# A change to a kernel

A Trainium2 kernel in raw Bass. Each change is traced through the code before it is run; then its result is given, and at the end why.

## The inputs

The reference program's inputs, by name, type and shape:

~~~text
x: float32 [12500, 64]
src: int32 [200000]
dst: int32 [200000]
edge_attr_2: float32 [200000, 2]
edge_type_8: int32 [200000]
L0_gnn_W1: float32 [9, 64, 64]
L0_gnn_root1: float32 [64, 64]
L0_gnn_b1: float32 [64]
L0_gnn_W2: float32 [9, 64, 64]
L0_gnn_root2: float32 [64, 64]
L0_gnn_b2: float32 [64]
L1_gnn_W1: float32 [8, 64, 64]
L1_gnn_root1: float32 [64, 64]
L1_gnn_b1: float32 [64]
L1_gnn_W2: float32 [8, 64, 64]
L1_gnn_root2: float32 [64, 64]
L1_gnn_b2: float32 [64]
~~~

## The kernel

This version passes the check below.

~~~python
from contextlib import ExitStack
import concourse.bass as bass
from concourse import mybir
FP32 = mybir.dt.float32
INT32 = mybir.dt.int32
ALU = mybir.AluOpType
ACT = mybir.ActivationFunctionType
AX = mybir.AxisListType
NODES, EDGES, D = 12500, 200000, 64
P = 128
WINDOW = 128
ROWS = -(-NODES // P)
NODES_UP = ROWS * P
GROUP = 14
CHUNK = 2
CHUNKS = GROUP // CHUNK
GROUPS = -(-EDGES // (P * GROUP))
PAIRS = GROUPS // 2 - 1
TAIL = -(-EDGES // P) - (GROUPS - 1) * GROUP
TILES = GROUPS * GROUP
ACC_ROWS = NODES_UP + WINDOW
SPLINE_K, RELATIONS = 9, 8
LAYER_K = [SPLINE_K, SPLINE_K, RELATIONS, RELATIONS]
LAYERS = len(LAYER_K)
LAST_N = 1 << 17
MAX_PASSES = -(-(NODES + 1) // WINDOW)
PARTS = [(0, 24), (24, 48), (48, 72), (72, ROWS)]
LONGEST = max(b - a for a, b in PARTS)
BATCH = 8
BATCHES = -(-ROWS // BATCH)
EPS = 1e-5
MUL, ADD, SUB, MAX = ALU.mult, ALU.add, ALU.subtract, ALU.max
BANK = 512
SPLITS = {SPLINE_K: 2, RELATIONS: 1}
assert GROUPS % 2 == 0 and GROUP % CHUNK == 0
def gnn_kernel(nc, x, src, dst, attr, etype, weights, roots, biases, out):
    ctx = ExitStack()
    with ctx:
        def sb(name, shape, dt=FP32):
            return ctx.enter_context(nc.sbuf_tensor(name, shape, dt))
        def sem(name):
            return ctx.enter_context(nc.semaphore(name))
        table = {l: nc.dram_tensor(f"table{l}", (NODES_UP, D), FP32, kind="Internal").ap() for l in (0, 2)}
        acc = [nc.dram_tensor(f"acc{l}", (ACC_ROWS, D), FP32, kind="Internal").ap() for l in range(LAYERS - 1)]
        acc.append(out)
        xres = sb("xres", [P, ROWS, D])
        h = sb("h", [P, ROWS, D])
        basis = sb("basis", [P, 2, TILES, 3])
        rel = sb("rel", [P, TILES])
        srcs = sb("srcs", [P, TILES + 2 * GROUP], INT32)
        relation = sb("relation", [P, TILES])
        rows = sb("rows", [P, 2, GROUP, D])
        index = sb("index", [P, 2, GROUP], INT32)
        coef = sb("coef", [P, GROUP, SPLINE_K])
        relq = sb("relq", [P, GROUP])
        S = sb("S", [P, GROUP, WINDOW])
        M = sb("M", [P, GROUP, SPLINE_K * D])
        A_sb = sb("A_sb", [P, SPLINE_K * D])
        AT_sb = sb("AT_sb", [P, 5, P])
        acc_in = sb("acc_in", [P, D])
        acc_sum = sb("acc_sum", [P, D])
        acc_init = sb("acc_init", [P, ROWS, D])
        flat = M[:, :, :].rearrange("p t n -> p (t n)")
        attr_sb = flat[:, 0:2 * TILES].rearrange("p (a t) -> p a t", a=2)
        etype_sb = flat[:, 2 * TILES:3 * TILES].bitcast(INT32)
        squares = [flat[:, 3 * TILES + i * LONGEST * D:3 * TILES + (i + 1) * LONGEST * D] for i in range(2)]
        dst_sb = acc_init[:, :, :].rearrange("p r f -> p (r f)")[:, 0:TILES].bitcast(INT32)
        hT_sb = sb("hT_sb", [P, 2, 4 * P])
        W_sb = [sb(f"W{l}", [P, 5, D]) for l in range(LAYERS)]
        root_sb = [sb(f"root{l}", [P, 2 * D]) for l in range(LAYERS)]
        bias_sb = [sb(f"bias{l}", [P, D]) for l in range(LAYERS)]
        ident = sb("ident", [P, P])
        node_i = sb("node_i", [P, WINDOW], INT32)
        node = sb("node", [P, WINDOW])
        eps = sb("eps", [P, 1])
        zeros = sb("zeros", [P, D])
        least = sb("least", [P, 2, GROUPS])
        ends = sb("ends", [GROUPS, 2])
        ends_wide = sb("ends_wide", [GROUPS, 2, P])
        ends_i = sb("ends_i", [1, 2, GROUPS], INT32)
        span = sb("span", [1, GROUPS])
        tab = sb("tab", [1, GROUPS, 2], INT32)
        mean = sb("mean", [P, ROWS])
        var = sb("var", [P, ROWS])
        std = sb("std", [P, ROWS])
        A = ctx.enter_context(nc.psum_tensor("A", [P, 2, 1024], FP32))
        AT = ctx.enter_context(nc.psum_tensor("AT", [P, 2, 512], FP32))
        O = ctx.enter_context(nc.psum_tensor("O", [P, 2, 512], FP32))
        s_x = [sem(f"s_x{i}") for i in range(len(PARTS))]
        s_acc_back = [sem(f"s_acc_back{i}") for i in range(len(PARTS))]
        s_edges = [sem(f"s_edges_{n}") for n in ("src", "dst", "attr", "type")]
        s_weights = sem("s_weights")
        s_root_zero = sem("s_root_zero")
        s_const = sem("s_const")
        s_pool = sem("s_pool")
        s_node = sem("s_node")
        s_v = sem("s_v")
        s_basis_square = sem("s_basis_square")
        s_basis_linear = sem("s_basis_linear")
        s_basis = sem("s_basis")
        s_mean = sem("s_mean")
        s_centred = sem("s_centred")
        s_squares = sem("s_squares")
        s_var = sem("s_var")
        s_std = sem("s_std")
        s_h = sem("s_h")
        s_table = sem("s_table")
        s_finished = sem("s_finished")
        s_hT = sem("s_hT")
        s_hT_sb = sem("s_hT_sb")
        s_root = sem("s_root")
        s_init = sem("s_init")
        s_init_bias = sem("s_init_bias")
        s_acc_init = sem("s_acc_init")
        s_tab_min = sem("s_tab_min")
        s_tab_T = sem("s_tab_T")
        s_tab_ends = sem("s_tab_ends")
        s_tab_wide = sem("s_tab_wide")
        s_tab = sem("s_tab")
        s_index = sem("s_index")
        s_gathered = [[sem(f"s_gathered{a}_{c}") for c in range(CHUNKS)] for a in range(2)]
        s_rel = sem("s_rel")
        s_coef = sem("s_coef")
        s_vec_chunk = sem("s_vec_chunk")
        s_chunk_free = sem("s_chunk_free")
        s_A_sb = sem("s_A_sb")
        s_AT = sem("s_AT")
        s_AT_sb = sem("s_AT_sb")
        s_O = sem("s_O")
        s_sum = sem("s_sum")
        s_acc_load = sem("s_acc_load")
        s_acc_store = sem("s_acc_store")
        block = ctx.enter_context(nc.Block())
        def node_view(dram, a, b):
            return dram[0:NODES_UP, :].rearrange("(p r) f -> p r f", r=ROWS)[:, a:b, :]
        def wide(v, n):
            return v.unsqueeze(2).to_broadcast([P, v.shape[1], n])
        def tiles_of(c, last):
            return range(c * CHUNK, min((c + 1) * CHUNK, TAIL if last else GROUP))
        def chunks_of(last):
            return -(-TAIL // CHUNK) if last else CHUNKS
        def chunk_steps(c, last):
            return CHUNKS - c if c == chunks_of(last) - 1 else 1
        def gathered(l, side, c, pair, last=False):
            per_layer = PAIRS * CHUNK + len(tiles_of(c, side == 1))
            return pair * (16 * CHUNK) + 16 * (l * per_layer + len(tiles_of(c, last)))
        def counter(eng, name):
            reg = eng.alloc_register(name)
            eng.reg_mov(reg, 0)
            return reg
        @block.sync
        def _(eng):
            eng.dma_start(dst_sb, dst).then_inc(s_edges[1], 16)
            for i, (a, b) in enumerate(PARTS):
                eng.dma_start(xres[:, a:b, :], node_view(x, a, b)).then_inc(s_x[i], 16)
                if i == 0:
                    eng.dma_start(attr_sb, attr).then_inc(s_edges[2], 16)
            eng.dma_start(etype_sb, etype).then_inc(s_edges[3], 16)
            eng.dma_start(srcs[:, 0:TILES], src).then_inc(s_edges[0], 16)
            eng.dma_start(srcs[:, TILES:], src[:, 0:2 * GROUP]).then_inc(s_edges[0], 16)
            eng.dma_start(acc_in[:, :], x[0:P, :]).then_inc(s_acc_load, 16)
            passes = counter(eng, "sync_passes")
            first_row = counter(eng, "sync_first_row")
            stores = counter(eng, "sync_stores")
            sums = counter(eng, "sync_sums")
            for l in range(LAYERS):
                if l in table:
                    for i, (a, b) in enumerate(PARTS):
                        eng.wait_ge(s_h, len(PARTS) * (l // 2) + i + 1)
                        eng.dma_start(node_view(table[l], a, b), h[:, a:b, :]).then_inc(s_table, 16)
                eng.wait_ge(s_init, BATCHES * (l + 1))
                eng.dma_start(node_view(acc[l], 0, ROWS), acc_init[:, :, :]).then_inc(s_acc_init, 16)
                eng.dma_start(acc[l][NODES_UP:ACC_ROWS, :], zeros[:, :]).then_inc(s_acc_store, 16)
                eng.wait_ge(s_acc_init, 16 * (l + 1))
                if l == 0:
                    eng.wait_ge(s_tab, 1)
                with eng.Fori(0, GROUPS) as g:
                    start = eng.value_load(tab[0:1, bass.ds(g, 1), 0:1].rearrange("p a b -> p (a b)"),
                                           min_val=0, max_val=NODES)
                    count = eng.value_load(tab[0:1, bass.ds(g, 1), 1:2].rearrange("p a b -> p (a b)"),
                                           min_val=1, max_val=MAX_PASSES)
                    eng.reg_mov(first_row, start)
                    with eng.Fori(0, count):
                        n = eng.snap(passes, min_val=0, max_val=LAST_N)
                        window = acc[l][bass.ds(eng.snap(first_row, min_val=0, max_val=NODES), WINDOW), :]
                        eng.reg_mov(stores, n * 16 + 16 * (l + 1))
                        eng.reg_mov(sums, n + (l + 2))
                        eng.wait_ge(s_acc_store, stores)
                        eng.wait_ge(s_sum, sums)
                        eng.dma_start(acc_in[:, :], window).then_inc(s_acc_load, 16)
                        eng.wait_ge(s_sum, n + (l + 3))
                        eng.dma_start(window, acc_sum[:, :]).then_inc(s_acc_store, 16)
                        eng.reg_add(passes, passes, 1)
                        eng.reg_add(first_row, first_row, WINDOW)
                n = eng.snap(passes, min_val=0, max_val=LAST_N)
                eng.reg_mov(stores, n * 16 + 16 * (l + 1))
                eng.wait_ge(s_acc_store, stores)
                eng.sem_inc(s_finished, 1)
                if l == LAYERS - 1:
                    break
                eng.wait_ge(s_table, 16 * len(PARTS) * (l // 2 + 1))
                eng.wait_ge(s_root, BATCHES * (l + 1))
                for i, (a, b) in enumerate(PARTS):
                    eng.dma_start(h[:, a:b, :], node_view(acc[l], a, b)).then_inc(s_acc_back[i], 16)
        @block.gpsimd
        def _(eng):
            eng.memset(ident[:, :], 0.0).then_inc(s_pool, 1)
            eng.wait_ge(s_pool, 1)
            eng.affine_select(out=ident[:, :], in_=ident[:, :], compare_op=ALU.not_equal, fill=1.0,
                              base=0, pattern=[[-1, P]], channel_multiplier=1).then_inc(s_const, 1)
            eng.iota(node_i[:, :], pattern=[[1, WINDOW]], base=0, channel_multiplier=0).then_inc(s_const, 1)
            eng.wait_ge(s_basis_square, 2)
            eng.tensor_tensor(basis[:, :, :, 1], attr_sb, basis[:, :, :, 1], SUB).then_inc(s_basis_linear, 1)
            eng.tensor_tensor(basis[:, :, :, 0], basis[:, :, :, 2], attr_sb, SUB).then_inc(s_basis_linear, 1)
            groups = counter(eng, "gpsimd_groups")
            for l in range(LAYERS):
                if l == 2:
                    for i, (a, b) in enumerate(PARTS):
                        eng.wait_ge(s_mean, i + 1)
                        eng.tensor_tensor(h[:, a:b, :], xres[:, a:b, :], wide(mean[:, a:b], D), SUB)\
                           .then_inc(s_centred, 1)
                if l in table:
                    source = table[l]
                    eng.wait_ge(s_table, 16 * len(PARTS) * (l // 2 + 1))
                else:
                    source = acc[l - 1]
                    eng.wait_ge(s_finished, l)
                def gather(side, number=None, last=False):
                    if number is None:
                        group = eng.snap(groups, min_val=0, max_val=LAYERS * GROUPS)
                        eng.wait_ge(s_index, group + 1)
                        eng.reg_add(groups, groups, 1)
                    else:
                        eng.wait_ge(s_index, number + 1)
                    for c in range(chunks_of(last)):
                        for t in tiles_of(c, last):
                            eng.indirect_dma_start(
                                rows[:, side, t, :], None, source,
                                bass.IndirectOffsetOnAxis(ap=index[:, side, t:t + 1], axis=0),
                            ).then_inc(s_gathered[side][c], 16)
                with eng.Fori(0, PAIRS):
                    gather(0)
                    gather(1)
                gather(0, (l + 1) * GROUPS - 2)
                gather(1, (l + 1) * GROUPS - 1, last=True)
                eng.reg_add(groups, groups, 2)
        @block.scalar
        def _(eng):
            eng.wait_ge(s_root_zero, 1)
            for l in range(LAYERS):
                full, rest = divmod(LAYER_K[l] * D, P)
                eng.dma_start(root_sb[l][0:D, 0:D], roots[l]).then_inc(s_weights, 16)
                eng.dma_start(root_sb[l][D:P, D:2 * D], roots[l]).then_inc(s_weights, 16)
                eng.dma_start(bias_sb[l][:, :], biases[l].rearrange("(a f) -> a f", a=1).to_broadcast([P, D]))\
                   .then_inc(s_weights, 16)
                eng.dma_start(W_sb[l][:, 0:full, :],
                              weights[l][0:full * P, :].rearrange("(c p) f -> p c f", p=P)).then_inc(s_weights, 16)
                if rest:
                    eng.dma_start(W_sb[l][0:rest, full, :], weights[l][full * P:, :]).then_inc(s_weights, 16)
            def norm(done):
                for i, (a, b) in enumerate(PARTS):
                    count = len(PARTS) * done + i
                    eng.wait_ge(s_centred, count + 1)
                    if count >= 2:
                        eng.wait_ge(s_var, count - 1)
                    eng.activation(squares[i % 2][:, 0:(b - a) * D], h[:, a:b, :].rearrange("p r f -> p (r f)"),
                                   ACT.Square).then_inc(s_squares, 1)
                    if i:
                        deviation(done, i - 1)
                deviation(done, len(PARTS) - 1)
            def deviation(done, i):
                a, b = PARTS[i]
                eng.wait_ge(s_var, len(PARTS) * done + i + 1)
                eng.activation(std[:, a:b], var[:, a:b], ACT.Sqrt, bias=eps[:, 0:1], scale=1.0 / D)                   .then_inc(s_std, 1)
            def evacuate_A(l, n):
                eng.wait_ge(s_chunk_free, n * CHUNKS + CHUNKS)
                eng.wait_ge(s_AT, n + (l + 1))
                banks, width = SPLITS[LAYER_K[l]], LAYER_K[l] * D
                eng.activation(A_sb[:, 0:width].rearrange("p (b n) -> p b n", b=banks),
                               A[:, bass.ds((n + 1) % 2, 1), 0:banks * BANK]
                               .rearrange("p a (b n) -> p (a b) n", b=banks)[:, :, 0:width // banks],
                               ACT.Copy).then_inc(s_A_sb, 1)
            def evacuate_AT(l, n):
                full, rest = divmod(LAYER_K[l] * D, P)
                eng.wait_ge(s_AT, n + (l + 2))
                eng.wait_ge(s_O, n + (l + 1))
                last = eng.activation(AT_sb[:, 0:full, :].rearrange("p c n -> p (c n)"),
                                      AT[:, 0, 0:full * P], ACT.Copy)
                if rest:
                    last = eng.activation(AT_sb[0:rest, full, :], AT[0:rest, 1, 0:P], ACT.Copy)
                last.then_inc(s_AT_sb, 1)
            eng.wait_ge(s_node, 1)
            eng.sem_inc(s_A_sb, 1)
            eng.sem_inc(s_AT_sb, 1)
            eng.wait_ge(s_edges[2], 16)
            eng.activation(basis[:, :, :, 1], attr_sb, ACT.Square).then_inc(s_basis_square, 1)
            eng.wait_ge(s_basis_square, 1)
            eng.activation(basis[:, :, :, 2], basis[:, :, :, 1], ACT.Copy, scale=0.5).then_inc(s_basis_square, 1)
            passes = counter(eng, "scalar_passes")
            for l in range(LAYERS):
                if l in table:
                    norm(l // 2)
                if l == 0:
                    eng.wait_ge(s_basis_linear, 2)
                    eng.activation(basis[:, :, :, 0:2], basis[:, :, :, 0:2], ACT.Copy, bias=0.5).then_inc(s_basis, 1)
                    eng.wait_ge(s_edges[3], 16)
                    eng.activation(relation[:, :], etype_sb, ACT.Copy).then_inc(s_basis, 1)
                for b in range(BATCHES):
                    eng.wait_ge(s_hT, l * BATCHES + b + 1)
                    if b >= 2:
                        eng.wait_ge(s_root, l * BATCHES + b - 1)
                    w = min(BATCH, ROWS - b * BATCH) * D
                    eng.activation(hT_sb[:, b % 2, 0:w], AT[:, b % 2, 0:w], ACT.Relu).then_inc(s_hT_sb, 1)
                if l == 0:
                    eng.wait_ge(s_tab, 1)
                with eng.Fori(0, GROUPS) as g:
                    count = eng.value_load(tab[0:1, bass.ds(g, 1), 1:2].rearrange("p a b -> p (a b)"),
                                           min_val=1, max_val=MAX_PASSES)
                    with eng.Fori(0, count):
                        n = eng.snap(passes, min_val=0, max_val=LAST_N)
                        evacuate_A(l, n)
                        evacuate_AT(l, n)
                        eng.reg_add(passes, passes, 1)
                n = eng.snap(passes, min_val=0, max_val=LAST_N)
                evacuate_A(l, n)
                evacuate_AT(l, n)
        @block.tensor
        def _(eng):
            eng.wait_ge(s_const, 2)
            eng.wait_ge(s_node, 1)
            def transpose_batch(l, b):
                part = next(i for i, (lo, hi) in enumerate(PARTS) if b * BATCH < hi)
                if l in table:
                    eng.wait_ge(s_h, len(PARTS) * (l // 2) + part + 1)
                else:
                    eng.wait_ge(s_acc_back[part], 16 * l)
                if b >= 2:
                    eng.wait_ge(s_hT_sb, l * BATCHES + b - 1)
                n = min(BATCH, ROWS - b * BATCH) // 2
                for t in range(n):
                    r = b * BATCH + 2 * t
                    last = eng.transpose(AT[:, b % 2, t * P:(t + 1) * P],
                                         h[:, r:r + 2, :].rearrange("p r f -> p (r f)"), ident[:, :])
                last.then_inc(s_hT, 1)
            def root_batch(l, b):
                eng.wait_ge(s_hT_sb, l * BATCHES + b + 1)
                if b >= 2:
                    eng.wait_ge(s_init, l * BATCHES + b - 1)
                n = min(BATCH, ROWS - b * BATCH) // 2
                for t in range(n):
                    last = eng.matmul(O[:, b % 2, t * 2 * D:(t + 1) * 2 * D], hT_sb[:, b % 2, t * P:(t + 1) * P],
                                      root_sb[l][:, :], start=True, stop=True)
                last.then_inc(s_root, 1)
            def group_tables():
                eng.wait_ge(s_tab_min, 1)
                for i in range(2):
                    last = eng.transpose(AT[0:GROUPS, 0, i * P:(i + 1) * P], least[:, i, :], ident[:, :])
                last.then_inc(s_tab_T, 1)
                eng.wait_ge(s_tab_ends, 1)
                for i in range(2):
                    last = eng.matmul(O[:, 0, i * P:i * P + GROUPS], ends_wide[:, i, :], ident[0:GROUPS, 0:GROUPS],
                                      start=True, stop=True)
                last.then_inc(s_tab_wide, 1)
            def transpose_A(l, n):
                full, rest = divmod(LAYER_K[l] * D, P)
                eng.wait_ge(s_A_sb, n + (l + 2))
                eng.wait_ge(s_AT_sb, n + (l + 1))
                for c in range(full):
                    last = eng.transpose(AT[:, 0, c * P:(c + 1) * P], A_sb[:, c * P:(c + 1) * P], ident[:, :])
                if rest:
                    last = eng.transpose(AT[0:rest, 1, 0:P], A_sb[:, full * P:full * P + rest], ident[:, :])
                last.then_inc(s_AT, 1)
            def project(l, n):
                full, rest = divmod(LAYER_K[l] * D, P)
                eng.wait_ge(s_AT_sb, n + (l + 2))
                eng.wait_ge(s_sum, n + (l + 1))
                for c in range(full):
                    last = eng.matmul(O[:, 0, 0:D], AT_sb[:, c, :], W_sb[l][:, c, :],
                                      start=(c == 0), stop=(c == full - 1 and not rest))
                if rest:
                    last = eng.matmul(O[:, 0, 0:D], AT_sb[0:rest, full, :], W_sb[l][0:rest, full, :],
                                      start=False, stop=True)
                last.then_inc(s_O, 1)
            passes = counter(eng, "tensor_passes")
            for l in range(LAYERS):
                if l == 0:
                    group_tables()
                    eng.wait_ge(s_tab, 1)
                    eng.wait_ge(s_weights, 16 * sum(4 + (k * D % P > 0) for k in LAYER_K))
                    eng.sem_inc(s_chunk_free, CHUNKS)
                    eng.sem_inc(s_AT, 1)
                    eng.sem_inc(s_O, 1)
                transpose_batch(l, 0)
                for b in range(BATCHES):
                    if b + 1 < BATCHES:
                        transpose_batch(l, b + 1)
                    root_batch(l, b)
                banks, width = SPLITS[LAYER_K[l]], LAYER_K[l] * D // SPLITS[LAYER_K[l]]
                def group(g, last=False):
                    count = eng.value_load(tab[0:1, bass.ds(g, 1), 1:2].rearrange("p a b -> p (a b)"),
                                           min_val=1, max_val=MAX_PASSES)
                    with eng.Fori(0, count):
                        n = eng.snap(passes, min_val=0, max_val=LAST_N)
                        buf = eng.snap(n % 2, min_val=0, max_val=1)
                        eng.wait_ge(s_A_sb, n + (l + 1))
                        for c in range(chunks_of(last)):
                            eng.wait_ge(s_vec_chunk, n * CHUNKS + (c + chunk_steps(c, last)))
                            for t in tiles_of(c, last):
                                for i in range(banks):
                                    done = eng.matmul(A[:, bass.ds(buf, 1), i * BANK:i * BANK + width]
                                                      .rearrange("p a n -> p (a n)"),
                                                      S[:, t, :], M[:, t, i * width:(i + 1) * width],
                                                      start=(t == 0), stop=(t == (TAIL if last else GROUP) - 1))
                            done.then_inc(s_chunk_free, chunk_steps(c, last))
                            if c == 1:
                                transpose_A(l, n)
                            if c == 3:
                                project(l, n)
                        eng.reg_add(passes, passes, 1)
                with eng.Fori(0, GROUPS - 1) as g:
                    group(g)
                group(GROUPS - 1, last=True)
                n = eng.snap(passes, min_val=0, max_val=LAST_N)
                transpose_A(l, n)
                project(l, n)
        @block.vector
        def _(eng):
            steps = [0]
            def step(ins):
                steps[0] += 1
                ins.then_inc(s_v, 1)
            def settled():
                eng.wait_ge(s_v, steps[0])
            for l in range(LAYERS):
                step(eng.memset(root_sb[l][:, :], 0.0))
            settled()
            eng.memset(eps[:, :], EPS).then_inc(s_root_zero, 1)
            eng.memset(zeros[:, :], 0.0)
            eng.memset(A[:, :, :], 0.0).then_inc(s_node, 1)
            eng.wait_ge(s_const, 2)
            step(eng.tensor_copy(node[:, :], node_i[:, :]))
            eng.sem_inc(s_sum, 1)
            eng.sem_inc(s_rel, 1)
            def norm(done):
                for i, (a, b) in enumerate(PARTS):
                    if not done:
                        eng.wait_ge(s_x[i], 16)
                    else:
                        eng.wait_ge(s_acc_back[i], 16 * 2)
                        step(eng.scalar_tensor_tensor(out=xres[:, a:b, :], in0=h[:, a:b, :], scalar=0.0,
                                                      in1=xres[:, a:b, :], op0=MAX, op1=ADD))
                    settled()
                    step(eng.tensor_reduce(mean[:, a:b], xres[:, a:b, :], AX.X, ADD))
                    settled()
                    if done:
                        eng.tensor_scalar(mean[:, a:b], mean[:, a:b], 1.0 / D, None, MUL).then_inc(s_mean, 1)
                    else:
                        step(eng.tensor_scalar(mean[:, a:b], mean[:, a:b], 1.0 / D, None, MUL))
                        settled()
                        eng.tensor_tensor(h[:, a:b, :], xres[:, a:b, :], wide(mean[:, a:b], D), SUB)\
                           .then_inc(s_centred, 1)
                    if i:
                        variance(done, i - 1)
                    if i > 1:
                        scaled(done, i - 2)
                variance(done, len(PARTS) - 1)
                scaled(done, len(PARTS) - 2)
                scaled(done, len(PARTS) - 1)
            def variance(done, i):
                a, b = PARTS[i]
                eng.wait_ge(s_squares, len(PARTS) * done + i + 1)
                eng.tensor_reduce(var[:, a:b], squares[i % 2][:, 0:(b - a) * D].rearrange("p (r f) -> p r f", f=D),
                                  AX.X, ADD).then_inc(s_var, 1)
            def scaled(done, i):
                a, b = PARTS[i]
                eng.wait_ge(s_std, len(PARTS) * done + i + 1)
                step(eng.reciprocal(std[:, a:b], std[:, a:b]))
                settled()
                eng.scalar_tensor_tensor(out=h[:, a:b, :], in0=h[:, a:b, :], scalar=0.0,
                                         in1=wide(std[:, a:b], D), op0=MAX, op1=MUL).then_inc(s_h, 1)
            def group_tables():
                eng.wait_ge(s_edges[1], 16)
                step(eng.tensor_copy(rel[:, :], dst_sb))
                settled()
                by_group = rel[:, :].rearrange("p (g t) -> p g t", t=GROUP)
                step(eng.tensor_reduce(least[:, 0, :], by_group, AX.X, ALU.min))
                eng.tensor_reduce(least[:, 1, :], by_group, AX.X, MAX).then_inc(s_tab_min, 1)
                eng.wait_ge(s_tab_T, 1)
                step(eng.tensor_reduce(ends[:, 0:1], AT[0:GROUPS, 0, 0:P], AX.X, ALU.min))
                step(eng.tensor_reduce(ends[:, 1:2], AT[0:GROUPS, 0, P:2 * P], AX.X, MAX))
                settled()
                eng.tensor_copy(ends_wide[:, :, :], ends[:, :].unsqueeze(2).to_broadcast([GROUPS, 2, P]))\
                   .then_inc(s_tab_ends, 1)
                eng.wait_ge(s_tab_wide, 1)
                step(eng.tensor_tensor(by_group, by_group,
                                       O[:, 0, 0:GROUPS].unsqueeze(2).to_broadcast([P, GROUPS, GROUP]), SUB))
                step(eng.tensor_copy(ends_i[0:1, :, :],
                                     O[0:1, 0, 0:2 * P].rearrange("p (a g) -> p a g", a=2)[:, :, 0:GROUPS]))
                settled()
                step(eng.tensor_tensor(ends_i[0:1, 1, :], ends_i[0:1, 1, :], ends_i[0:1, 0, :], SUB))
                step(eng.tensor_copy(tab[0:1, :, 0], ends_i[0:1, 0, :]))
                settled()
                step(eng.tensor_scalar(ends_i[0:1, 1, :], ends_i[0:1, 1, :], WINDOW.bit_length() - 1, None,
                                       ALU.arith_shift_right))
                settled()
                step(eng.tensor_scalar(span[0:1, :], ends_i[0:1, 1, :], 1.0, None, ADD))
                settled()
                eng.tensor_copy(tab[0:1, :, 1], span[0:1, :]).then_inc(s_tab, 1)
            def group_coef(l, tile0):
                if LAYER_K[l] == SPLINE_K:
                    return eng.tensor_tensor(
                        coef[:, :, :].rearrange("p t (i j) -> p t i j", j=3),
                        basis[:, 0, bass.ds(tile0, GROUP), :].unsqueeze(3).to_broadcast([P, GROUP, 3, 3]),
                        basis[:, 1, bass.ds(tile0, GROUP), :].unsqueeze(2).to_broadcast([P, GROUP, 3, 3]), MUL)
                return eng.tensor_tensor(
                    coef[:, :, 0:RELATIONS],
                    relation[:, bass.ds(tile0, GROUP)].unsqueeze(2).to_broadcast([P, GROUP, RELATIONS]),
                    node[:, 0:RELATIONS].unsqueeze(1).to_broadcast([P, GROUP, RELATIONS]), ALU.is_equal)
            def flush(l, n):
                eng.wait_ge(s_O, n + (l + 2))
                eng.wait_ge(s_acc_load, n * 16 + 16)
                eng.tensor_tensor(acc_sum[:, :], O[:, 0, 0:D], acc_in[:, :], ADD).then_inc(s_sum, 1)
            passes = counter(eng, "vector_passes")
            for l in range(LAYERS):
                if l == 0:
                    group_tables()
                    norm(0)
                    eng.wait_ge(s_edges[0], 32)
                    for side in range(2):
                        eng.tensor_copy(index[:, side, :], srcs[:, side * GROUP:(side + 1) * GROUP])\
                           .then_inc(s_index, 1)
                    eng.wait_ge(s_weights, 16 * sum(4 + (k * D % P > 0) for k in LAYER_K))
                if l == 2:
                    norm(1)
                if l:
                    eng.wait_ge(s_acc_init, 16 * l)
                for b in range(BATCHES):
                    eng.wait_ge(s_root, l * BATCHES + b + 1)
                    r0, r1 = b * BATCH, min(ROWS, (b + 1) * BATCH)
                    eng.tensor_tensor(acc_init[:, r0:r1, :],
                                      O[:, b % 2, 0:(r1 - r0) * D].rearrange("p (r f) -> p r f", f=D),
                                      bias_sb[l][:, :].unsqueeze(1).to_broadcast([P, r1 - r0, D]), ADD)\
                       .then_inc(s_init_bias if l == LAYERS - 1 else s_init, 1)
                    if l == LAYERS - 1:
                        eng.wait_ge(s_init_bias, b + 1)
                        eng.tensor_tensor(acc_init[:, r0:r1, :], acc_init[:, r0:r1, :], xres[:, r0:r1, :], ADD)\
                           .then_inc(s_init, 1)
                if l == 0:
                    eng.wait_ge(s_basis, 2)
                ks = LAYER_K[l]
                def group(g, side, pair, last=False):
                    count = eng.value_load(tab[0:1, bass.ds(g, 1), 1:2].rearrange("p a b -> p (a b)"),
                                           min_val=1, max_val=MAX_PASSES)
                    tile0 = g * GROUP if isinstance(g, int) else eng.snap(g * GROUP, min_val=0, max_val=TILES - GROUP)
                    n = eng.snap(passes, min_val=0, max_val=LAST_N)
                    eng.wait_ge(s_rel, n + g + (l * GROUPS + 1))
                    eng.tensor_copy(relq[:, :], rel[:, bass.ds(tile0, GROUP)]).then_inc(s_rel, 1)
                    group_coef(l, tile0).then_inc(s_coef, 1)
                    with eng.Fori(0, count):
                        n = eng.snap(passes, min_val=0, max_val=LAST_N)
                        eng.wait_ge(s_rel, n + g + (l * GROUPS + 2))
                        eng.wait_ge(s_coef, g + (l * GROUPS + 1))
                        for c in range(chunks_of(last)):
                            tiles = tiles_of(c, last)
                            t0, t1 = tiles[0], tiles[-1] + 1
                            eng.wait_ge(s_chunk_free, n * CHUNKS + (c + 1))
                            eng.tensor_tensor(S[:, t0:t1, :],
                                              node[:, :].unsqueeze(1).to_broadcast([P, t1 - t0, WINDOW]),
                                              relq[:, t0:t1].unsqueeze(2).to_broadcast([P, t1 - t0, WINDOW]),
                                              ALU.is_equal)
                            eng.wait_ge(s_gathered[side][c], gathered(l, side, c, pair, last))
                            for t in tiles:
                                done = eng.scalar_tensor_tensor(
                                    out=M[:, t, 0:ks * D].rearrange("p (k f) -> p k f", f=D),
                                    in0=rows[:, side, t:t + 1, :].to_broadcast([P, ks, D]), scalar=0.0,
                                    in1=coef[:, t, 0:ks].unsqueeze(2).to_broadcast([P, ks, D]),
                                    op0=MAX, op1=MUL)
                            done.then_inc(s_vec_chunk, chunk_steps(c, last))
                        flush(l, n)
                        eng.wait_ge(s_vec_chunk, n * CHUNKS + CHUNKS)
                        eng.tensor_scalar(relq[:, :], relq[:, :], float(WINDOW), None, SUB).then_inc(s_rel, 1)
                        eng.reg_add(passes, passes, 1)
                    n = eng.snap(passes, min_val=0, max_val=LAST_N)
                    eng.wait_ge(s_vec_chunk, n * CHUNKS)
                    eng.tensor_copy(index[:, side, :], srcs[:, bass.ds(tile0 + 2 * GROUP, GROUP)])\
                       .then_inc(s_index, 1)
                with eng.Fori(0, PAIRS) as pair:
                    for side in range(2):
                        group(eng.snap(pair * 2 + side, min_val=0, max_val=GROUPS - 3), side, pair)
                group(GROUPS - 2, 0, PAIRS)
                group(GROUPS - 1, 1, PAIRS, last=True)
                n = eng.snap(passes, min_val=0, max_val=LAST_N)
                flush(l, n)
    return nc
def kernel(**inputs):
    import numpy as np
    import concourse.bacc as bacc
    from concourse.bass_utils import run_bass_kernel_spmd
    def by_tile(a, fill):
        a = np.asarray(a)
        up = np.full((TILES * P,) + a.shape[1:], fill, a.dtype)
        up[:EDGES] = a
        return np.ascontiguousarray(np.moveaxis(up.reshape((TILES, P) + a.shape[1:]), 1, 0))
    x = np.zeros((NODES_UP, D), np.asarray(inputs["x"]).dtype)
    x[:NODES] = inputs["x"]
    arrays = {
        "x": x,
        "src": by_tile(inputs["src"], 0),
        "dst": by_tile(inputs["dst"], NODES),
        "attr": np.ascontiguousarray(np.moveaxis(by_tile(inputs["edge_attr_2"], 0), 2, 1)),
        "etype": by_tile(inputs["edge_type_8"], 0),
    }
    for part in ("L0", "L1"):
        for n in ("1", "2"):
            w = np.asarray(inputs[f"{part}_gnn_W{n}"])
            arrays[f"W_{part}_{n}"] = np.ascontiguousarray(w.reshape(-1, D))
            arrays[f"root_{part}_{n}"] = np.ascontiguousarray(inputs[f"{part}_gnn_root{n}"])
            arrays[f"b_{part}_{n}"] = np.ascontiguousarray(inputs[f"{part}_gnn_b{n}"])
    nc = bacc.Bacc("TRN2", target_bir_lowering=False, num_devices=1)
    aps = {name: nc.dram_tensor(name, a.shape, mybir.dt.from_np(a.dtype), kind="ExternalInput").ap()
           for name, a in arrays.items()}
    out = nc.dram_tensor("out", (ACC_ROWS, D), FP32, kind="ExternalOutput").ap()
    layers = [f"{part}_{n}" for part in ("L0", "L1") for n in ("1", "2")]
    gnn_kernel(nc, aps["x"], aps["src"], aps["dst"], aps["attr"], aps["etype"],
               [aps["W_" + s] for s in layers], [aps["root_" + s] for s in layers],
               [aps["b_" + s] for s in layers], out)
    got = run_bass_kernel_spmd(nc, [arrays], core_ids=[0])
    return got.results[0]["out"][:NODES]
~~~

## The check

Each version is built for the chip and then run in the instruction-level simulator with its race detector on. The run must end, and the outputs must be finite and agree with the reference within bounds. A version can fail by a data race, a semaphore race, a deadlock, NaN or inf, wrong values, a read of memory that it has not written, or a refusal by the build. The simulator fills memory that was never written with NaN and refuses most reads of bytes that still belong to an earlier tile.

## Change 1, to the kernel above

~~~diff
--- before.py
+++ after.py
@@ -15,7 +15,8 @@
 CHUNK = 2
 CHUNKS = GROUP // CHUNK
 GROUPS = -(-EDGES // (P * GROUP))
-PAIRS = GROUPS // 2 - 1
+RING = 3
+TRIPS = (GROUPS - 1) // RING
 TAIL = -(-EDGES // P) - (GROUPS - 1) * GROUP
 TILES = GROUPS * GROUP
 ACC_ROWS = NODES_UP + WINDOW
@@ -32,7 +33,7 @@
 MUL, ADD, SUB, MAX = ALU.mult, ALU.add, ALU.subtract, ALU.max
 BANK = 512
 SPLITS = {SPLINE_K: 2, RELATIONS: 1}
-assert GROUPS % 2 == 0 and GROUP % CHUNK == 0
+assert (GROUPS - 1) % RING == 0 and GROUP % CHUNK == 0
 def gnn_kernel(nc, x, src, dst, attr, etype, weights, roots, biases, out):
     ctx = ExitStack()
     with ctx:
@@ -47,10 +48,10 @@
         h = sb("h", [P, ROWS, D])
         basis = sb("basis", [P, 2, TILES, 3])
         rel = sb("rel", [P, TILES])
-        srcs = sb("srcs", [P, TILES + 2 * GROUP], INT32)
+        srcs = sb("srcs", [P, TILES + RING * GROUP], INT32)
         relation = sb("relation", [P, TILES])
-        rows = sb("rows", [P, 2, GROUP, D])
-        index = sb("index", [P, 2, GROUP], INT32)
+        rows = sb("rows", [P, RING, GROUP, D])
+        index = sb("index", [P, RING, GROUP], INT32)
         coef = sb("coef", [P, GROUP, SPLINE_K])
         relq = sb("relq", [P, GROUP])
         S = sb("S", [P, GROUP, WINDOW])
@@ -78,6 +79,7 @@
         ends = sb("ends", [GROUPS, 2])
         ends_wide = sb("ends_wide", [GROUPS, 2, P])
         ends_i = sb("ends_i", [1, 2, GROUPS], INT32)
+        starts = sb("starts", [P, GROUPS])
         span = sb("span", [1, GROUPS])
         tab = sb("tab", [1, GROUPS, 2], INT32)
         mean = sb("mean", [P, ROWS])
@@ -96,7 +98,8 @@
         s_node = sem("s_node")
         s_v = sem("s_v")
         s_basis_square = sem("s_basis_square")
-        s_basis_linear = sem("s_basis_linear")
+        s_target = sem("s_target")
+        s_starts = sem("s_starts")
         s_basis = sem("s_basis")
         s_mean = sem("s_mean")
         s_centred = sem("s_centred")
@@ -118,7 +121,7 @@
         s_tab_wide = sem("s_tab_wide")
         s_tab = sem("s_tab")
         s_index = sem("s_index")
-        s_gathered = [[sem(f"s_gathered{a}_{c}") for c in range(CHUNKS)] for a in range(2)]
+        s_gathered = [[sem(f"s_gathered{a}_{c}") for c in range(CHUNKS)] for a in range(RING)]
         s_rel = sem("s_rel")
         s_coef = sem("s_coef")
         s_vec_chunk = sem("s_vec_chunk")
@@ -141,9 +144,9 @@
             return -(-TAIL // CHUNK) if last else CHUNKS
         def chunk_steps(c, last):
             return CHUNKS - c if c == chunks_of(last) - 1 else 1
-        def gathered(l, side, c, pair, last=False):
-            per_layer = PAIRS * CHUNK + len(tiles_of(c, side == 1))
-            return pair * (16 * CHUNK) + 16 * (l * per_layer + len(tiles_of(c, last)))
+        def gathered(l, place, c, trip, last=False):
+            per_layer = TRIPS * CHUNK + (len(tiles_of(c, True)) if place == 0 else 0)
+            return trip * (16 * CHUNK) + 16 * (l * per_layer + len(tiles_of(c, last)))
         def counter(eng, name):
             reg = eng.alloc_register(name)
             eng.reg_mov(reg, 0)
@@ -157,7 +160,9 @@
                     eng.dma_start(attr_sb, attr).then_inc(s_edges[2], 16)
             eng.dma_start(etype_sb, etype).then_inc(s_edges[3], 16)
             eng.dma_start(srcs[:, 0:TILES], src).then_inc(s_edges[0], 16)
-            eng.dma_start(srcs[:, TILES:], src[:, 0:2 * GROUP]).then_inc(s_edges[0], 16)
+            eng.dma_start(srcs[:, TILES:TILES + (RING - 1) * GROUP], src[:, GROUP:RING * GROUP])\
+               .then_inc(s_edges[0], 16)
+            eng.dma_start(srcs[:, TILES + (RING - 1) * GROUP:], src[:, 0:GROUP]).then_inc(s_edges[0], 16)
             eng.dma_start(acc_in[:, :], x[0:P, :]).then_inc(s_acc_load, 16)
             passes = counter(eng, "sync_passes")
             first_row = counter(eng, "sync_first_row")
@@ -210,8 +215,14 @@
                               base=0, pattern=[[-1, P]], channel_multiplier=1).then_inc(s_const, 1)
             eng.iota(node_i[:, :], pattern=[[1, WINDOW]], base=0, channel_multiplier=0).then_inc(s_const, 1)
             eng.wait_ge(s_basis_square, 2)
-            eng.tensor_tensor(basis[:, :, :, 1], attr_sb, basis[:, :, :, 1], SUB).then_inc(s_basis_linear, 1)
-            eng.tensor_tensor(basis[:, :, :, 0], basis[:, :, :, 2], attr_sb, SUB).then_inc(s_basis_linear, 1)
+            eng.tensor_tensor(basis[:, :, :, 1], attr_sb, basis[:, :, :, 1], SUB).then_inc(s_pool, 1)
+            eng.tensor_tensor(basis[:, :, :, 0], basis[:, :, :, 2], attr_sb, SUB).then_inc(s_pool, 1)
+            eng.wait_ge(s_pool, 3)
+            eng.tensor_scalar(basis[:, :, :, 0:2], basis[:, :, :, 0:2], 0.5, None, ADD).then_inc(s_basis, 1)
+            by_group = rel[:, :].rearrange("p (g t) -> p g t", t=GROUP)
+            eng.wait_ge(s_tab_min, 2)
+            eng.wait_ge(s_starts, 1)
+            eng.tensor_tensor(by_group, by_group, wide(starts[:, :], GROUP), SUB).then_inc(s_rel, 1)
             groups = counter(eng, "gpsimd_groups")
             for l in range(LAYERS):
                 if l == 2:
@@ -225,25 +236,23 @@
                 else:
                     source = acc[l - 1]
                     eng.wait_ge(s_finished, l)
-                def gather(side, number=None, last=False):
-                    if number is None:
+                def gather(place, last=False):
+                    for c in range(chunks_of(last)):
+                        for t in tiles_of(c, last):
+                            eng.indirect_dma_start(
+                                rows[:, place, t, :], None, source,
+                                bass.IndirectOffsetOnAxis(ap=index[:, place, t:t + 1], axis=0),
+                            ).then_inc(s_gathered[place][c], 16)
+                eng.wait_ge(s_index, l * GROUPS + RING)
+                with eng.Fori(0, TRIPS):
+                    for place in range(RING):
                         group = eng.snap(groups, min_val=0, max_val=LAYERS * GROUPS)
                         eng.wait_ge(s_index, group + 1)
                         eng.reg_add(groups, groups, 1)
-                    else:
-                        eng.wait_ge(s_index, number + 1)
-                    for c in range(chunks_of(last)):
-                        for t in tiles_of(c, last):
-                            eng.indirect_dma_start(
-                                rows[:, side, t, :], None, source,
-                                bass.IndirectOffsetOnAxis(ap=index[:, side, t:t + 1], axis=0),
-                            ).then_inc(s_gathered[side][c], 16)
-                with eng.Fori(0, PAIRS):
-                    gather(0)
-                    gather(1)
-                gather(0, (l + 1) * GROUPS - 2)
-                gather(1, (l + 1) * GROUPS - 1, last=True)
-                eng.reg_add(groups, groups, 2)
+                        gather(place)
+                eng.wait_ge(s_index, (l + 1) * GROUPS)
+                gather(0, last=True)
+                eng.reg_add(groups, groups, 1)
         @block.scalar
         def _(eng):
             eng.wait_ge(s_root_zero, 1)
@@ -260,6 +269,9 @@
             def norm(done):
                 for i, (a, b) in enumerate(PARTS):
                     count = len(PARTS) * done + i
+                    if count == 3:
+                        eng.wait_ge(s_tab_wide, 1)
+                        eng.activation(starts[:, :], A[:, 0, BANK:BANK + GROUPS], ACT.Copy).then_inc(s_starts, 1)
                     eng.wait_ge(s_centred, count + 1)
                     if count >= 2:
                         eng.wait_ge(s_var, count - 1)
@@ -292,19 +304,18 @@
             eng.wait_ge(s_node, 1)
             eng.sem_inc(s_A_sb, 1)
             eng.sem_inc(s_AT_sb, 1)
+            eng.wait_ge(s_edges[1], 16)
+            eng.activation(rel[:, :], dst_sb, ACT.Copy).then_inc(s_target, 1)
             eng.wait_ge(s_edges[2], 16)
             eng.activation(basis[:, :, :, 1], attr_sb, ACT.Square).then_inc(s_basis_square, 1)
             eng.wait_ge(s_basis_square, 1)
             eng.activation(basis[:, :, :, 2], basis[:, :, :, 1], ACT.Copy, scale=0.5).then_inc(s_basis_square, 1)
+            eng.wait_ge(s_edges[3], 16)
+            eng.activation(relation[:, :], etype_sb, ACT.Copy).then_inc(s_basis, 1)
             passes = counter(eng, "scalar_passes")
             for l in range(LAYERS):
                 if l in table:
                     norm(l // 2)
-                if l == 0:
-                    eng.wait_ge(s_basis_linear, 2)
-                    eng.activation(basis[:, :, :, 0:2], basis[:, :, :, 0:2], ACT.Copy, bias=0.5).then_inc(s_basis, 1)
-                    eng.wait_ge(s_edges[3], 16)
-                    eng.activation(relation[:, :], etype_sb, ACT.Copy).then_inc(s_basis, 1)
                 for b in range(BATCHES):
                     eng.wait_ge(s_hT, l * BATCHES + b + 1)
                     if b >= 2:
@@ -352,13 +363,13 @@
                                       root_sb[l][:, :], start=True, stop=True)
                 last.then_inc(s_root, 1)
             def group_tables():
-                eng.wait_ge(s_tab_min, 1)
+                eng.wait_ge(s_tab_min, 2)
                 for i in range(2):
-                    last = eng.transpose(AT[0:GROUPS, 0, i * P:(i + 1) * P], least[:, i, :], ident[:, :])
+                    last = eng.transpose(A[0:GROUPS, 0, i * P:(i + 1) * P], least[:, i, :], ident[:, :])
                 last.then_inc(s_tab_T, 1)
                 eng.wait_ge(s_tab_ends, 1)
                 for i in range(2):
-                    last = eng.matmul(O[:, 0, i * P:i * P + GROUPS], ends_wide[:, i, :], ident[0:GROUPS, 0:GROUPS],
+                    last = eng.matmul(A[:, 0, BANK + i * P:BANK + i * P + GROUPS], ends_wide[:, i, :], ident[0:GROUPS, 0:GROUPS],
                                       start=True, stop=True)
                 last.then_inc(s_tab_wide, 1)
             def transpose_A(l, n):
@@ -440,7 +451,6 @@
             eng.wait_ge(s_const, 2)
             step(eng.tensor_copy(node[:, :], node_i[:, :]))
             eng.sem_inc(s_sum, 1)
-            eng.sem_inc(s_rel, 1)
             def norm(done):
                 for i, (a, b) in enumerate(PARTS):
                     if not done:
@@ -459,6 +469,12 @@
                         settled()
                         eng.tensor_tensor(h[:, a:b, :], xres[:, a:b, :], wide(mean[:, a:b], D), SUB)\
                            .then_inc(s_centred, 1)
+                    if not done and i == 0:
+                        group_least()
+                    if not done and i == 2:
+                        group_ends()
+                    if not done and i == 3:
+                        group_passes()
                     if i:
                         variance(done, i - 1)
                     if i > 1:
@@ -478,24 +494,23 @@
                 settled()
                 eng.scalar_tensor_tensor(out=h[:, a:b, :], in0=h[:, a:b, :], scalar=0.0,
                                          in1=wide(std[:, a:b], D), op0=MAX, op1=MUL).then_inc(s_h, 1)
-            def group_tables():
-                eng.wait_ge(s_edges[1], 16)
-                step(eng.tensor_copy(rel[:, :], dst_sb))
-                settled()
+            def group_least():
+                eng.wait_ge(s_target, 1)
                 by_group = rel[:, :].rearrange("p (g t) -> p g t", t=GROUP)
-                step(eng.tensor_reduce(least[:, 0, :], by_group, AX.X, ALU.min))
+                eng.tensor_reduce(least[:, 0, :], by_group, AX.X, ALU.min).then_inc(s_tab_min, 1)
                 eng.tensor_reduce(least[:, 1, :], by_group, AX.X, MAX).then_inc(s_tab_min, 1)
+            def group_ends():
                 eng.wait_ge(s_tab_T, 1)
-                step(eng.tensor_reduce(ends[:, 0:1], AT[0:GROUPS, 0, 0:P], AX.X, ALU.min))
-                step(eng.tensor_reduce(ends[:, 1:2], AT[0:GROUPS, 0, P:2 * P], AX.X, MAX))
+                step(eng.tensor_reduce(ends[:, 0:1], A[0:GROUPS, 0, 0:P], AX.X, ALU.min))
+                step(eng.tensor_reduce(ends[:, 1:2], A[0:GROUPS, 0, P:2 * P], AX.X, MAX))
                 settled()
                 eng.tensor_copy(ends_wide[:, :, :], ends[:, :].unsqueeze(2).to_broadcast([GROUPS, 2, P]))\
                    .then_inc(s_tab_ends, 1)
+            def group_passes():
                 eng.wait_ge(s_tab_wide, 1)
-                step(eng.tensor_tensor(by_group, by_group,
-                                       O[:, 0, 0:GROUPS].unsqueeze(2).to_broadcast([P, GROUPS, GROUP]), SUB))
-                step(eng.tensor_copy(ends_i[0:1, :, :],
-                                     O[0:1, 0, 0:2 * P].rearrange("p (a g) -> p a g", a=2)[:, :, 0:GROUPS]))
+                eng.wait_ge(s_starts, 1)
+                step(eng.tensor_copy(ends_i[0:1, :, :], A[0:1, 0, BANK:BANK + 2 * P]
+                                     .rearrange("p (a g) -> p a g", a=2)[:, :, 0:GROUPS]))
                 settled()
                 step(eng.tensor_tensor(ends_i[0:1, 1, :], ends_i[0:1, 1, :], ends_i[0:1, 0, :], SUB))
                 step(eng.tensor_copy(tab[0:1, :, 0], ends_i[0:1, 0, :]))
@@ -523,11 +538,10 @@
             passes = counter(eng, "vector_passes")
             for l in range(LAYERS):
                 if l == 0:
-                    group_tables()
                     norm(0)
-                    eng.wait_ge(s_edges[0], 32)
-                    for side in range(2):
-                        eng.tensor_copy(index[:, side, :], srcs[:, side * GROUP:(side + 1) * GROUP])\
+                    eng.wait_ge(s_edges[0], 48)
+                    for place in range(RING):
+                        eng.tensor_copy(index[:, place, :], srcs[:, place * GROUP:(place + 1) * GROUP])\
                            .then_inc(s_index, 1)
                     eng.wait_ge(s_weights, 16 * sum(4 + (k * D % P > 0) for k in LAYER_K))
                 if l == 2:
@@ -548,7 +562,7 @@
                 if l == 0:
                     eng.wait_ge(s_basis, 2)
                 ks = LAYER_K[l]
-                def group(g, side, pair, last=False):
+                def group(g, place, trip, last=False):
                     count = eng.value_load(tab[0:1, bass.ds(g, 1), 1:2].rearrange("p a b -> p (a b)"),
                                            min_val=1, max_val=MAX_PASSES)
                     tile0 = g * GROUP if isinstance(g, int) else eng.snap(g * GROUP, min_val=0, max_val=TILES - GROUP)
@@ -568,11 +582,11 @@
                                               node[:, :].unsqueeze(1).to_broadcast([P, t1 - t0, WINDOW]),
                                               relq[:, t0:t1].unsqueeze(2).to_broadcast([P, t1 - t0, WINDOW]),
                                               ALU.is_equal)
-                            eng.wait_ge(s_gathered[side][c], gathered(l, side, c, pair, last))
+                            eng.wait_ge(s_gathered[place][c], gathered(l, place, c, trip, last))
                             for t in tiles:
                                 done = eng.scalar_tensor_tensor(
                                     out=M[:, t, 0:ks * D].rearrange("p (k f) -> p k f", f=D),
-                                    in0=rows[:, side, t:t + 1, :].to_broadcast([P, ks, D]), scalar=0.0,
+                                    in0=rows[:, place, t:t + 1, :].to_broadcast([P, ks, D]), scalar=0.0,
                                     in1=coef[:, t, 0:ks].unsqueeze(2).to_broadcast([P, ks, D]),
                                     op0=MAX, op1=MUL)
                             done.then_inc(s_vec_chunk, chunk_steps(c, last))
@@ -582,13 +596,12 @@
                         eng.reg_add(passes, passes, 1)
                     n = eng.snap(passes, min_val=0, max_val=LAST_N)
                     eng.wait_ge(s_vec_chunk, n * CHUNKS)
-                    eng.tensor_copy(index[:, side, :], srcs[:, bass.ds(tile0 + 2 * GROUP, GROUP)])\
+                    eng.tensor_copy(index[:, place, :], srcs[:, bass.ds(tile0 + RING * GROUP, GROUP)])\
                        .then_inc(s_index, 1)
-                with eng.Fori(0, PAIRS) as pair:
-                    for side in range(2):
-                        group(eng.snap(pair * 2 + side, min_val=0, max_val=GROUPS - 3), side, pair)
-                group(GROUPS - 2, 0, PAIRS)
-                group(GROUPS - 1, 1, PAIRS, last=True)
+                with eng.Fori(0, TRIPS) as trip:
+                    for place in range(RING):
+                        group(eng.snap(trip * RING + place, min_val=0, max_val=GROUPS - 2), place, trip)
+                group(GROUPS - 1, 0, TRIPS, last=True)
                 n = eng.snap(passes, min_val=0, max_val=LAST_N)
                 flush(l, n)
     return nc
~~~

### Trace

1. Hunks in order.
- Constants: `RING = 3`, `TRIPS`, and a new assert.
- `srcs`, `rows` and `index` grow to three places; `starts` is new.
- Semaphores: `s_basis_linear` goes, `s_target` and `s_starts` come, and `s_gathered` becomes 3x7. `gathered()` is rewritten.
- Sync: the `srcs` tail arrives in two DMAs.
- GpSimd: finishes `basis`, subtracts `starts` from `rel` and increments `s_rel`; the gather loop runs over three places.
- Scalar: writes `rel` and `starts`, and converts `relation` earlier.
- Tensor: the group tables move from AT and O into A, buffer 0, both banks.
- Vector: `sem_inc(s_rel)` is dropped; tables are split into `group_least`, `group_ends` and `group_passes` inside `norm(0)`; the ring replaces the pair.

2. Constants. GROUPS = ceil(200000/1792) = 112. 111 % 3 = 0, so the assert holds and TRIPS = 37. TAIL = 1563 - 1554 = 9, TILES = 1568, ROWS = 98.

3. Space in bytes per partition. xres, h and acc_init 75264; basis 37632 (112896); rel 6272, srcs 1610*4 = 6440, relation 6272 (131880); rows 10752 (142632); index, coef, relq 728 (143360); S 7168, M 32256 (182784); A_sb 2304, AT_sb 2560, acc_in/acc_sum 512 (188160); hT_sb 4096, W 5120, root 2048, bias 1024 (200448); ident, node_i, node 1536, eps 4, zeros 256 (202244); least 896, ends 8, ends_wide 1024, ends_i 896, starts 448, span 448, tab 896 (206860); mean, var, std 1176 (208036). The Trainium skill's SBUF page gives about 208 KiB usable, 212992. The margin is about 4,800 bytes, more than small alignment padding of about fifty tensors would take. Semaphores number about 74 of the 256 on the core, of which some are reserved.

4. Does the ring of indices carry the right sources across a layer? After group g, place g % 3 gets `srcs[(g+3)*14 ...]`. g = 108 loads group 111 into place 0. g = 109 reads slot 112, which holds `src[:, 14:28]`, group 1, into place 1. g = 110 reads slot 113, group 2, into place 2. g = 111 reads slot 114, group 0, into place 0, ending at column 1610, the end of `srcs`. All match, and `wait_ge(s_edges[0], 48)` covers three DMAs.

5. `s_index` values. Three initial increments, then group g of layer l brings the count to 112l + g + 4. Group j >= 3 needs the load made by j - 3, value 112l + j + 1, and the gather waits for `group + 1`, the same number. Group 0 of layer 1 is loaded last (value 115), later than group 1 (113). A plain wait for 113 would be too early; `eng.wait_ge(s_index, l * GROUPS + RING)` asks for 115. The last gather waits for 112(l+1), the value for j = 111. The counter adds 111 in the loop and 1 after, giving 112.

6. Can a gather overwrite rows still being read? The index reload follows `eng.wait_ge(s_vec_chunk, n * CHUNKS)`, so every M write of that group is complete before `s_index` rises. Can the index be overwritten under a gather? Vector has waited on each used chunk's full count first. Closed both ways.

7. `s_gathered` counts. Place 0, c = 0: per_layer = 37*2 + 2 = 76. Layer 0 trip 0 waits for 32, trip 36 for 1184, the last group for 37*32 + 32 = 1216; layer 1 trip 0 for 16*(76+2) = 1248. c = 4 has one tile in the last group: per_layer 75, last wait 1184 + 16 = 1200. c = 5 has `range(10, 9)`, length 0, per_layer 74, and no wait in the last group. Places 1 and 2: 74. The next gather on a place cannot start until vector releases it, so no later DMA fills an earlier count, the hazard the skill's DMA page describes for shared semaphores.

8. `rel`. Scalar writes it after `s_edges[1]`, then `s_target`. Vector waits for `s_target`, reads twice, and raises `s_tab_min` twice. GpSimd waits for `s_tab_min` 2 and `s_starts` 1 before writing in place, so both reads are done and `starts` is complete. Its increment is the only one that can meet vector's first `s_rel` wait, n + g + 1 = 1, since vector's own increments come after it. Later values are as before because one starting increment replaced another. `dst_sb` lies in `acc_init`; vector first writes that long after `s_target`. Closed.

9. `basis`. With a the attribute, GpSimd writes a - a² and a²/2 - a, then waits `s_pool` 3 (one memset, two tensor ops) and adds 0.5 to both columns. The skill warns that Pool instructions are not a barrier, and this wait covers it. Column 2 is left alone, right for a²/2. All operands are SBUF. `s_basis` has two increments, one per engine, and vector's wait for 2 needs both. That wait also protects `attr_sb` and `etype_sb` inside M, as M's first vector write by `scalar_tensor_tensor` is later. `squares` begins at column 4704, after etype, and ends at 8032 of 8064.

10. PSUM. A is four banks. The transposes write bank 0, partitions 0:112; matmuls write [128,112] at columns 512 and 640 of A's buffer 0, both in bank 1, not crossing 1024. The second `start=True` clears bits but not data, as the skill's PSUM page says, and neither accumulates. Tensor has waited for `s_node`, so the memset is over. Vector reads bank 0 after `s_tab_T`. Scalar reads bank 1 after `s_tab_wide`; does vector collide with it there? `eng.wait_ge(s_starts, 1)` in `group_passes` puts vector after. Tensor next writes A only after `s_tab`, which follows both reads. Pass 0 evacuates buffer 1, still the memset zeros.

11. Does the interleaving in `norm(0)` deadlock? Vector i=0: centred 1, least. i=1: centred 2, variance 0 (squares 1). i=2: centred 3, `group_ends` waits for `s_tab_T`, which tensor gives after `s_tab_min` 2. Then variance 1 (squares 2) and scaled 0, whose `s_std` 1 scalar gives at its i=1 once var is 1. Scalar i=2: square 2 (centred 3, var 1), deviation 1 (var 2, from vector i=2). Scalar i=3 waits for `s_tab_wide`, which needs only `s_tab_ends` from vector i=2, then writes `starts` before waiting for centred 4. Vector i=3 raises centred 4 and waits for `s_starts`: satisfied. No cycle. `count == 3` occurs only with done = 0. Scalar's earlier wait for etype depends only on sync DMAs issued without waits.

12. `settled()` counts. The steps in `group_ends` and `group_passes` are traced once and add to `steps[0]` in program order. ends, ends_i, span each have a settled wait between write and use. `tab` is read by vector's `value_load` after `s_root`, and tensor reached `s_root` only after `s_tab`.

13. Shapes. `wide(starts, GROUP)` is [P,112,14], matching `by_group`. starts[p,g] is ends[g,0], the group's minimum, as O gave before. The snap bound 110 equals 36*3 + 2. Up to 42 gathers may now be outstanding instead of 28. Each has 128 rows, 5376 row descriptors, under the 16384 that a 16-partition, 16 KiB ring of 16-byte descriptors holds.

14. Weighing. No fault was found. The riskiest new access is the gather of group 0 in a new layer, whose index is loaded last of three; `eng.wait_ge(s_index, l * GROUPS + RING)` closes it. Next is the shared read of A's bank 1, closed by `s_starts`. What remains uncertain is register pressure from the third unrolled group on vector. The forecast is a pass.

Verdict before the run: it passes the check (chance of passing: 88 in 100).

### Result

The version passed the check.

## Why change 1 passed

A near version failed with a data race:

~~~text
PsumBankConflict: PSUM bank conflict (core 0): DVE READ(A) and the earlier Activation READ(A) both use PSUM bank 1, partitions 0-31, and nothing orders them: the earlier instruction is Activation instruction #28 and engine DVE is only synchronized with Activation instructions through #25.
Prior Instruction I-1232 : ACT Activation wait:S[s_tab_wide]>=1 out=[dt.float32@starts_set:[[112, 128], [1, 112]]] in=[dt.float32@A_set+512:[[2048, 128], [1, 112]], 0, 1, 0] func=ActivationFunctionType.Copy  update:S[s_starts]++1
[cut]
~~~

From that version to this one:

~~~diff
--- before.py
+++ after.py
@@ -509,4 +509,5 @@
             def group_passes():
                 eng.wait_ge(s_tab_wide, 1)
+                eng.wait_ge(s_starts, 1)
                 step(eng.tensor_copy(ends_i[0:1, :, :], A[0:1, 0, BANK:BANK + 2 * P]
                                      .rearrange("p (a g) -> p a g", a=2)[:, :, 0:GROUPS]))
@@ -520,5 +521,4 @@
                 step(eng.tensor_scalar(span[0:1, :], ends_i[0:1, 1, :], 1.0, None, ADD))
                 settled()
-                eng.wait_ge(s_starts, 1)
                 eng.tensor_copy(tab[0:1, :, 1], span[0:1, :]).then_inc(s_tab, 1)
             def group_coef(l, tile0):
~~~

The tightest new spot is bank 1 of `A`. After `s_tab_wide`, two engines read it. ScalarE copies `A[:, 0, BANK:BANK + GROUPS]` into `starts`, and VectorE copies `A[0:1, 0, BANK:BANK + 2 * P]` into `ends_i`. Both touch the quadrant of partitions 0-31; VectorE reads only partition 0 of it. `eng.wait_ge(s_starts, 1)` stands before VectorE's copy, and only ScalarE's finished read raises `s_starts`, so the reads are ordered.

The near version ran the copy after `s_tab_wide` alone and waited for `s_starts` only before the last write of `tab`. Its message names this pair: "DVE READ(A) and the earlier Activation READ(A)", bank 1, partitions 0-31, with the Activation side waiting on `s_tab_wide` and raising `s_starts`. The late wait still kept TensorE's later writes behind the read, but not VectorE's read.

The deciding rule is in the message and on the Trainium skill's PSUM page: two different engines on one bank and quadrant collide, reads against reads included.

The earlier wait adds no cycle. ScalarE reads `starts` from `A` before it waits for centred 4, and needs only `s_tab_wide`, which VectorE enabled in `group_ends` at part 2.

The ring holds too: `eng.wait_ge(s_index, l * GROUPS + RING)` asks for 115 in layer 1, where group 0's indices arrive last. A version without it: not run.

The trace in hindsight. The forecast was right. Step 10 decided it: it asked whether VectorE collides with ScalarE in bank 1 and closed that with `eng.wait_ge(s_starts, 1)`, the wait whose position the near version had wrong. Step 11 showed that this wait makes no cycle. Step 14 ranked the new layer's group 0 gather first and the bank read second; both were closed by the right lines. The recounts agree: 208036 bytes with about 4,800 to spare, 74 semaphores, `s_index` 115, and gather waits of 1184, 1216, 1248 and 1200. The pass settles for build and simulator the doubts about padding and about register pressure from the third unrolled group, which was a guess. The descriptor ring with 42 gathers outstanding is not settled for the chip.

To carry over. When a change gives a second engine a read of a PSUM result, check that a wait on one reader's completion stands before the other's read of that bank and quadrant; both waiting for the producer, or a wait placed after the second read, does not order them.
